# A change to a kernel

A Trainium2 kernel in Tile. Each change is traced through the code before it is run; then its result is given, and at the end why.

## The inputs

The reference program's inputs, by name, type and shape:

~~~text
x: float32 [16, 1024, 256]
adj: int32 [1024, 1024]
L0_gnn_mlp1_w: float32 [256, 512]
L0_gnn_mlp1_b: float32 [512]
L0_gnn_mlp2_w: float32 [512, 256]
L0_gnn_mlp2_b: float32 [256]
L0_gnn_W_fc: float32 [512, 512]
L0_gnn_a_fc: float32 [1024, 1]
L0_gnn_W_hand: float32 [256, 256]
L0_gnn_a_hand: float32 [512, 1]
L1_gnn_W: float32 [256, 256]
L1_gnn_a: float32 [512, 1]
~~~

## The kernel

This version passes the check below. Parts that the changes do not touch are left out, as marked.

~~~python
from contextlib import ExitStack
import concourse.bass as bass
import concourse.tile as tile
from concourse import mybir
from concourse._compat import with_exitstack
from concourse.masks import make_identity
F32 = mybir.dt.float32
BF16 = mybir.dt.bfloat16
I32 = mybir.dt.int32
U8 = mybir.dt.uint8
AF = mybir.ActivationFunctionType
OP = mybir.AluOpType
AX = mybir.AxisListType
PSUM = bass.MemoryType.PSUM
P = 128
HALF = 512
BIG = 1.0e30
EPS = 1e-5
SLOPE_A = 0.2
SLOPE_B = 0.01
from functools import partial
SPREAD = 60.0
W_MIN = 1.0e-27
D_MIN = 1.0e-7
@with_exitstack
def fast_path(ctx: ExitStack, tc: tile.TileContext, alarm, x, adj, w1, b1, w2, b2, w_fc, a_fc,
              w_hand, a_hand, w_l1, a_l1, out):
    nc = tc.nc
    NB, N, F = x.shape
    H = w1.shape[1]
    NT = N // P
    FC = F // P
    HC = H // P
    NH = N // HALF
    TH = HALF // P
    R = H + 2
    K = H + 1
    const = ctx.enter_context(tc.tile_pool(name="const", bufs=1))
    big = ctx.enter_context(tc.tile_pool(name="big", bufs=1))
    work = ctx.enter_context(tc.tile_pool(name="work", bufs=2))
    small = ctx.enter_context(tc.tile_pool(name="small", bufs=3))
    psum = ctx.enter_context(tc.tile_pool(name="psum", bufs=1, space=PSUM))
    dram = ctx.enter_context(tc.tile_pool(name="dram", bufs=1, space=bass.MemoryType.DRAM))
    def mm_psum(name):
        return psum.tile([P, HALF], F32, tag="mm", name=name, bufs=4)
    def tr_psum(name):
        return psum.tile([P, HALF], F32, tag="tr", name=name, bufs=2)
    def bc_psum(name):
        return psum.tile([P, NH * HALF], F32, tag="bc", name=name, bufs=1)
    def load_x(b, name):
        xt = big.tile([P, NT, F], F32, tag="x", name=f"{name}_{b}", bufs=3)
        src = x[b].rearrange("(t p) f -> p t f", p=P)
        for part in ((slice(0, TH), slice(TH, NT)) if name == "xn" and b == 0 else (slice(0, NT),)):
            nc.sync.dma_start(xt[:, part], src[:, part])
        return xt
    x_first = load_x(0, "xn")
    ident = const.tile([P, P], F32, name="ident")
    make_identity(nc, ident)
    ident16 = const.tile([P, P], BF16, name="ident16")
    nc.vector.tensor_copy(ident16, ident)
    power = const.tile([P, NT], F32, name="power")
    nc.vector.memset(power, -0.5)
    neg1 = const.tile([P, 1], F32, name="neg1")
    nc.vector.memset(neg1, -1.0)
    upto = const.tile([P, P], F32, name="upto")
# ... lines 66 to 68 left out
    after = const.tile([P, P], F32, name="after")
    nc.vector.tensor_scalar(after, upto, -1.0, 1.0, op0=OP.mult, op1=OP.add)
    w1_sb = const.tile([P, FC, H], F32, name="w1_sb")
    nc.sync.dma_start(w1_sb, w1.rearrange("(c p) h -> p c h", p=P))
    b1_sb = const.tile([P, HC], F32, name="b1_sb")
    nc.sync.dma_start(b1_sb, b1.rearrange("(c p) -> p c", p=P))
    b2_sb = const.tile([P, FC], F32, name="b2_sb")
    nc.sync.dma_start(b2_sb, b2.rearrange("(c p) -> p c", p=P))
    def broadcast_rows(src, n):
        return bass.AP(tensor=src.tensor, offset=src.offset, ap=[[0, P], [1, n]])
    def attention_weight(src, vec, kc, fo, parts, name):
# ... lines 80 to 82 left out
        t = const.tile([P, kc, parts, per + extra], F32, name=name)
# ... lines 84 to 87 left out
        a_bc = big.tile([P, 2, fo], F32, tag="seq" if parts == 2 else "hm", name=name + "_a",
# ... lines 89 to 91 left out
    def weight_columns(t, a_bc, kc, fo, parts):
        per = fo // parts
        lo = 0 if parts == 2 else 2
        for s in range(2):
            col = t[:, :, s, per] if parts == 2 else t[:, :, 0, s]
            for c in range(kc):
                acc = small.tile([P, 2], F32, tag="wacc", name="wacc")
                for g in range(parts):
                    junk = work.tile([P, K], F32, tag="part", name="wjunk")
# ... lines 101 to 110 left out
    for lo, n, tag, bufs in ((0, 4, "resT", 2), (4, 2, "onat", 1), (6, 2, "x", 3)):
        if tag == "x":
            x_second = load_x(1, "xn")
        a_t = big.tile([P, n, N], I32, tag=tag, name=f"adj_{lo}", bufs=bufs)
        nc.sync.dma_start(a_t, adj[lo * P:(lo + n) * P, :].rearrange("(t p) n -> p t n", p=P))
        adj_sb += [a_t[:, t, :] for t in range(n)]
    w2_sb = const.tile([P, HC, F], F32, name="w2_sb")
# ... lines 118 to 120 left out
    ones = const.tile([P, 1], F32, name="ones")
    nc.vector.memset(ones, 1.0)
    b2_less = const.tile([P, FC], F32, name="b2_less")
    def less_columns():
        for c in range(FC):
            ps = tr_psum(f"b2_ps_{c}")
            for kc in range(HC):
                nc.tensor.matmul(ps[:, 0:1], lhsT=w2_sb[:, kc, c * P:(c + 1) * P], rhs=ones,
                                 start=(kc == 0), stop=(kc == HC - 1))
            nc.vector.tensor_sub(b2_less[:, c:c + 1], b2_sb[:, c:c + 1], ps[:, 0:1])
    sorted_d = [nc.dram_tensor(f"sorted{k}", [N, R], F32, kind="Internal").ap() for k in range(2)]
    fine_d = [dram.tile([N + 1, 2 * K], F32, name=f"fine{k}") for k in range(2)]
    coarse_d = [dram.tile([P + 1, 2 * K], F32, name=f"coarse{k}") for k in range(2)]
    row_d = {s: [dram.tile([1, N], F32, name=f"row_{s}{k}") for k in range(2)] for s in "rb"}
    zero = work.tile([1, K], F32, tag="carry", name="zero", bufs=2)
# ... lines 136 to 140 left out
    edge = const.tile([P, NT, N], U8, name="edge")
    wrong = const.tile([P, 2, NT], F32, name="wrong")
    trouble = const.tile([P, 2], F32, name="trouble")
    nc.vector.memset(trouble, 0.0)
    def build_masks(t):
        a_t = adj_sb[t]
        valid = work.tile([P, N], BF16, tag="part", name=f"valid_{t}")
        count = small.tile([P, 1], F32, tag="count", name=f"count_{t}")
        nc.vector.tensor_scalar(valid, a_t, 0.0, None, op0=OP.is_gt, op1=OP.add, accum_out=count)
        junk = work.tile([P, N], U8, tag="junk", name=f"low_{t}", bufs=1)
# ... lines 151 to 153 left out
        pt = psum.tile([P, NT, P], BF16, tag="tr", name=f"mask_ps_{t}", bufs=2)
# ... lines 155 to 159 left out
    PAIR = 2 * P
    NQ = N // PAIR
    ATT = 8
    def at(lo, hi, steps):
        for i, step in enumerate(steps):
            table.append((lo + (hi - lo) * i / len(steps), len(table), step))
    def wait_for(later, earlier, reason):
        tc.add_manual_dep(later.ins, earlier.ins.name,
                          mybir.DependencyInfo(mybir.DependencyClass.Sync,
                                               mybir.DependencyReason.DATA), reason=reason)
    def cols(t2d, first=0, n=None):
        n = t2d.shape[1] if n is None else n
        return [t2d[:, first + u:first + u + 1] for u in range(n)]
    def row_broadcast(dst, col):
        for u in range(len(col)):
            nc.tensor.transpose(dst[:, u * P:(u + 1) * P], col[u].to_broadcast([P, P]), ident)
    def send_row(dst, col):
        nc.sync.dma_start(dst.rearrange("o (u i) -> i (o u)", i=P), col)
    class Norm:
        def __init__(self, get_x, b, which):
            self.get_x, self.name = get_x, f"{which}_{b}"
            self.mv = self.hT = None
            self.hn = {}
        def stats(self, t):
            if self.mv is None:
                self.mv = small.tile([P, NT, nc.vector.BN_AGGR_DIM], F32, tag="mv",
                                     name=f"mv{self.name}")
                self.rstd = small.tile([P, NT], F32, tag="rstd", name=f"rstd{self.name}")
            st = small.tile([P, nc.vector.BN_STATS_DIM], F32, tag="stats", name="stats")
            nc.vector.bn_stats(st, self.get_x()[:, t, :])
            nc.vector.bn_aggr(self.mv[:, t, :], st)
        def root(self, h):
            r = self.rstd[:, h * TH:(h + 1) * TH]
            nc.gpsimd.tensor_scalar_add(r, self.mv[:, h * TH:(h + 1) * TH, 1], EPS)
            nc.gpsimd.tensor_tensor(r, r, power[:, :TH], OP.pow)
        def center(self, t):
            hn = self.hn[t] = work.tile([P, F], F32, tag="hn", name=f"hn{self.name}_{t}", bufs=TH)
            nc.vector.tensor_scalar(hn, self.get_x()[:, t, :], self.mv[:, t, 0:1],
                                    self.rstd[:, t:t + 1], op0=OP.subtract, op1=OP.mult)
        def turn(self, t):
            h, u = divmod(t, TH)
            if self.hT is None:
                self.hT = big.tile([P, FC, N], F32, tag="hT", name=f"hT{self.name}", bufs=2)
# ... lines 203 to 211 left out
        def stats_steps(self, h):
            return [partial(self.stats, t) for t in tiles(h)] + [partial(self.root, h)]
        def turn_at(self, t0, h, ahead=2.5):
            at(t0 - ahead, t0 - ahead + 1.6, [partial(self.center, t) for t in tiles(h)])
            at(t0, t0 + 0.1, [partial(self.turn, t) for t in tiles(h)])
    def half(h):
        return slice(h * TH, (h + 1) * TH)
    def tiles(h):
        return range(h * TH, (h + 1) * TH)
    class Masked:
        ONES = 1
        def __init__(self, get_hT, w_sb, slope, b, which):
            self.get_hT, self.w_sb, self.slope, self.name = get_hT, w_sb, slope, f"{which}_{b}"
            self.b = b
            self.hm = None
            self.att = {}
            self.out = {}
        def project(self, t):
            if self.hm is None:
                self.hm = big.tile([P, NT, 2 + F + 2], F32, tag="hm", name=f"hm{self.name}",
                                   bufs=2)
                for i in range(self.ONES):
                    nc.gpsimd.memset(self.hm[:, :, 2 + F + i], (1.0, -1.0)[i])
            ps = mm_psum(f"p{self.name}_{t}")
            hT = self.get_hT()
            for c in range(FC):
                nc.tensor.matmul(ps[:, :2 + F], lhsT=hT[:, c, t * P:(t + 1) * P],
                                 rhs=self.w_sb[:, c, 0, :], start=(c == 0), stop=(c == FC - 1))
            nc.scalar.copy(self.hm[:, t, :2 + F], ps[:, :2 + F])
        def extremes(self):
            f2 = self.hm[:, :, 1]
            self.ext = small.tile([P, 2], F32, tag="ext", name=f"ext{self.name}")
            nc.vector.tensor_reduce(self.ext[:, 0:1], f2, AX.X, OP.max)
            nc.vector.tensor_reduce(self.ext[:, 1:2], f2, AX.X, OP.min)
        def vectors(self):
# ... lines 247 to 250 left out
            top = small.tile([P, 4], F32, tag="top", name=f"top{self.name}")
            nc.vector.tensor_reduce(top[:, 0:1], ext_ps[:, :P], AX.X, OP.max)
            g = small.tile([P, NT], F32, tag="g", name=f"g{self.name}")
# ... lines 254 to 258 left out
            self.qwd = qwd = small.tile([P, 3, NT], F32, tag="qwd", name=f"qwd{self.name}")
# ... lines 260 to 264 left out
        def send(self):
            send_row(row_d["b"][self.b % 2], self.qwd[:, 0, :])
        def row(self, sent=False):
            self.rows = work.tile([P, N], F32, tag="rows", name=f"rows{self.name}")
            if sent:
                nc.sync.dma_start(self.rows, row_d["b"][self.b % 2].to_broadcast([P, N]))
            else:
                rows_ps = bc_psum(f"rowsps{self.name}")
                row_broadcast(rows_ps, cols(self.qwd[:, 0, :]))
                nc.scalar.copy(self.rows, rows_ps)
        def scale(self, j):
            h = self.hm[:, j, 2:2 + F + self.ONES]
            nc.scalar.activation(h, h, AF.Copy, scale=self.qwd[:, 2, j:j + 1])
        def weight(self, q, j):
            a_t = big.tile([P, PAIR], F32, tag="att", name=f"att{self.name}_{q}_{j}", bufs=ATT)
            nc.vector.scalar_tensor_tensor(a_t, self.rows[:, q * PAIR:(q + 1) * PAIR],
                                           self.qwd[:, 1, j:j + 1],
                                           edge[:, j, q * PAIR:(q + 1) * PAIR], op0=OP.max,
                                           op1=OP.mult)
            self.att[q, j] = a_t
        def product(self, q, j):
            for t in (2 * q, 2 * q + 1):
                if j == 0:
                    self.out[t] = mm_psum(f"o{self.name}_{t}")
                nc.tensor.matmul(self.out[t][:, :F + self.ONES],
                                 lhsT=self.att[q, j][:, (t % 2) * P:(t % 2 + 1) * P],
                                 rhs=self.hm[:, j, 2:2 + F + self.ONES], start=(j == 0),
                                 stop=(j == NT - 1))
    class Gnn0(Masked):
        ONES = 2
        beside_gathers = False
        def finish(self, t):
            ps, name = self.out[t], f"{self.name}_{t}"
            rec = small.tile([P, 2], F32, tag="rec2", name=f"rec{name}")
            nc.vector.reciprocal(rec, ps[:, F:F + 2])
            e = work.tile([P, F], F32, tag="e2", name=f"e{name}", bufs=3)
            pos = work.tile([P, F], F32, tag="e1", name=f"pos{name}")
            nc.scalar.activation(e, ps[:, :F], AF.Relu, scale=rec[:, 1:2])
            nc.scalar.activation(pos, ps[:, :F], AF.Relu, scale=rec[:, 0:1])
            self.out[t] = e, pos
        def combine(self, t, o_nat):
            e, pos = self.out[t]
            nc.scalar.activation(e, e, AF.Exp, scale=-1.0)
            nc.scalar.activation(e, e, AF.Exp, bias=neg1)
            adder = nc.vector if self.beside_gathers else nc.gpsimd
            adder.tensor_add(pos, pos, o_nat[:, t, :])
            adder.tensor_add(e, e, pos)
            self.out[t] = e
        def update(self, t, xt):
            nc.vector.scalar_tensor_tensor(xt[:, t, :], self.out[t], 0.0, xt[:, t, :], op0=OP.max,
                                           op1=OP.add)
    class Gnn1(Masked):
        def finish(self, t):
            ps = self.out[t]
            rec = small.tile([P, 1], F32, tag="rec1", name=f"rec{self.name}_{t}")
            nc.vector.reciprocal(rec, ps[:, F:F + 1])
            r = work.tile([P, F], F32, tag="e1", name=f"r{self.name}_{t}")
            nc.scalar.activation(r, ps[:, :F], AF.Relu, scale=rec)
            self.out[t] = r
        def update(self, t, xt):
            nc.vector.tensor_add(xt[:, t, :], xt[:, t, :], self.out[t])
        def store(self, h, xt, b):
            nc.sync.dma_start(out[b, h * HALF:(h + 1) * HALF, :].rearrange("(t p) f -> p t f", p=P),
                              xt[:, h * TH:(h + 1) * TH, :])
    class Dense:
        def __init__(self, b):
            self.b = b
            self.resT = self.h_nat = self.oT = self.o_nat = None
            self.hps = {}
            self.writers, self.readers = [], []
            self.parts = {}
            self.got = {}
            self.dens = {}
            self.att = {}
            self.split = b == 0
        def mlp1(self, h, c, hT):
            if self.resT is None:
                self.resT = big.tile([P, HC, N], F32, tag="resT", name=f"resT_{self.b}", bufs=2)
            ps = mm_psum(f"m1_{self.b}_{h}_{c}")
            for kc in range(FC):
                nc.tensor.matmul(ps, lhsT=w1_sb[:, kc, c * P:(c + 1) * P],
                                 rhs=hT[:, kc, h * HALF:(h + 1) * HALF],
                                 start=(kc == 0), stop=(kc == FC - 1))
            nc.scalar.activation(self.resT[:, c, h * HALF:(h + 1) * HALF], ps, AF.Relu,
                                 bias=b1_sb[:, c:c + 1])
        def project(self, t, g):
            if self.h_nat is None:
                self.h_nat = big.tile([P, NT, 2, F + 1], F32, tag="seq", name=f"hnat_{self.b}",
                                      bufs=2)
                self.fs = small.tile([P, 2, NT], F32, tag="fs", name=f"fs_{self.b}")
# ... lines 355 to 362 left out
        def columns(self):
            nc.vector.tensor_copy(self.fs[:, 1, :], self.h_nat[:, :, 1, F])
            self.ext = small.tile([P, 1], F32, tag="extd", name=f"extd_{self.b}")
            nc.vector.tensor_reduce(self.ext, self.fs[:, 1, :], AX.X, OP.max)
        def send(self):
            send_row(row_d["r"][self.b % 2], self.fs[:, 1, :])
        def row(self, sent=False):
            self.r2 = work.tile([P, N], F32, tag="rows", name=f"r2_{self.b}")
            if sent:
                nc.sync.dma_start(self.r2, row_d["r"][self.b % 2].to_broadcast([P, N]))
            else:
                r2_ps = bc_psum(f"r2ps_{self.b}")
                row_broadcast(r2_ps, cols(self.fs[:, 1, :]))
                nc.scalar.copy(self.r2, r2_ps)
        def highest(self):
# ... lines 378 to 380 left out
            self.top = small.tile([P, 3], F32, tag="topd", name=f"topd_{b}")
# ... lines 382 to 385 left out
            self.ranks = small.tile([P, 3, NT], F32, tag="rank", name=f"rank_{b}")
            nc.gpsimd.memset(self.ranks[:, 0, :], 0.0)
            self.place = small.tile([P, NT], I32, tag="place", name=f"place_{b}")
            self.signs = small.tile([P, NT], F32, tag="signs", name=f"signs_{b}")
        def rank(self, t):
            r2, rank = self.r2, self.ranks
            s = self.fs[:, 1, t:t + 1]
            junk = work.tile([P, N], U8, tag="junk", name=f"junk_{self.b}_{t}", bufs=1)
# ... lines 394 to 404 left out
        def scatter(self, t):
            made = nc.gpsimd.indirect_dma_start(
                out=sorted_d[self.b % 2],
                out_offset=bass.IndirectOffsetOnAxis(ap=self.place[:, t:t + 1], axis=0),
                in_=self.h_nat[:, t].rearrange("p g f -> p (g f)"), in_offset=None)
            if self.b >= 2:
                for reader in dense[self.b - 2].readers:
                    wait_for(made, reader, "the buffer is read")
            for other in self.writers:
                tc.declare_no_dep(made.ins, other.ins, query=mybir.DependencyQuery.ANY_SYNC,
                                  reason="distinct rows")
            self.writers.append(made)
        def query(self):
            f1 = self.fs[:, 0, :]
            self.q = small.tile([P, NT], F32, tag="qd", name=f"qd_{self.b}")
            nc.vector.tensor_scalar(self.q, f1, self.top[:, 0:1], 0.0, op0=OP.add, op1=OP.max)
            nc.scalar.activation(self.q, self.q, AF.Exp, scale=SLOPE_A - 1.0)
        def sign(self, t):
            junk = work.tile([P, N], mybir.dt.int8, tag="junk2", name=f"junk2_{self.b}_{t}",
                             bufs=1)
            nc.scalar.activation(junk, self.r2, AF.Sign, bias=self.fs[:, 0, t:t + 1],
                                 accum_out=self.signs[:, t:t + 1])
        def count(self):
            self.k = k = small.tile([P, 2, NT], I32, tag="k", name=f"k_{self.b}")
            some = slice(TH if self.split else 0, NT)
            nc.vector.tensor_scalar(k[:, 0, some], self.signs[:, some], -0.5, N / 2, op0=OP.mult,
                                    op1=OP.add)
            nc.vector.tensor_scalar(k[:, 1, some], k[:, 0, some], 3, None,
                                    op0=OP.arith_shift_right)
        def read_sorted(self):
            if self.split:
                self.xs = [big.tile([P, TH, R], F32, tag=tag, name=f"xs_{self.b}_{h}", bufs=bufs)
                           for h, (tag, bufs) in enumerate((("onat", 1), ("x", 3)))]
            else:
                xs = big.tile([P, NT, R], F32, tag="seq", name=f"xs_{self.b}", bufs=2)
# ... lines 440 to 447 left out
        def sums_begin(self):
            b = self.b
            self.bd = small.tile([P, 2, NT], F32, tag="bd", name=f"bd_{b}")
            if self.split:
                self.tt = [big.tile([P, TH, K], F32, tag="hm", name=f"tt_{b}_{h}", bufs=2)
                           for h in range(2)]
            else:
                tt = big.tile([P, NT, K], F32, tag="seq", name=f"tt_{b}", bufs=2)
                self.tt = [tt[:, half(h), :] for h in range(2)]
                self.tt_all = tt
            self.all_t = work.tile([P, K], F32, tag="part", name=f"all_{b}")
            nc.gpsimd.memset(self.tt[0][:, 0, :], 0.0)
        def sums_weights(self, h):
            f2 = self.xs[h][:, :, K]
            nc.scalar.activation(self.bd[:, 1, half(h)], f2, AF.Exp, bias=self.top[:, 2:3],
                                 scale=SLOPE_A)
            nc.scalar.activation(self.bd[:, 0, half(h)], f2, AF.Exp, bias=self.top[:, 1:2],
                                 scale=1.0)
        def sum_before(self, r):
            row, bd = self.xs[r // TH][:, r % TH, :K], self.bd[:, 1, r:r + 1]
            tt = [self.tt[u // TH][:, u % TH, :] for u in range(NT)] + [self.all_t]
            if r == 0:
                nc.vector.tensor_scalar(tt[1], row, bd, None, op0=OP.mult)
            else:
                nc.vector.scalar_tensor_tensor(tt[r + 1], row, bd, tt[r], op0=OP.mult, op1=OP.add)
        def write_table(self, s):
            dst = fine_d[self.b % 2][:N, s * K:(s + 1) * K].rearrange("(p r) f -> p r f", p=P)
            if self.split:
                for h, part in enumerate(self.xs if s else self.tt):
                    nc.sync.dma_start(dst[:, half(h)], part[:, :, :K])
            else:
                nc.sync.dma_start(dst, self.xs_all[:, :, :K] if s else self.tt_all)
        def sum_behind(self, r):
            rows = [self.xs[u // TH][:, u % TH, :K] for u in range(NT)]
            bd = self.bd[:, 0, r:r + 1]
            if r == NT - 1:
                nc.vector.tensor_scalar(rows[r], rows[r], bd, None, op0=OP.mult)
            else:
                nc.vector.scalar_tensor_tensor(rows[r], rows[r], bd, rows[r + 1], op0=OP.mult,
                                               op1=OP.add)
        def carry(self, s):
            lhsT, total = ((upto, self.all_t), (after, self.xs[0][:, 0, :]))[s]
            carry = work.tile([P, K], F32, tag="carry", name=f"carry_{self.b}_{s}", bufs=2)
            for lo, n in ((0, F + 1), (F + 1, F)):
                ps = mm_psum(f"carry_{self.b}_{s}_{lo}")
                nc.tensor.matmul(ps[:, :n], lhsT=lhsT, rhs=total[:, lo:lo + n], start=True,
                                 stop=True)
                nc.scalar.copy(carry[:, lo:lo + n], ps[:, :n])
            coarse = coarse_d[self.b % 2]
            nc.sync.dma_start(coarse[:P, K:] if s else coarse[1:P + 1, :K], carry)
        def gather(self, h, coarse, u):
            if h not in self.got:
                n, tag = (2, "hm") if self.split else (TH, "seq")
                self.got[h] = [big.tile([P, n, 2 * K], F32, tag=tag, name=f"got_{self.b}_{h}_{i}",
# ... lines 502 to 510 left out
        def share(self, h):
            den = self.dens[h] = small.tile([P, 2, TH], F32, tag="den", name=f"den_{self.b}_{h}")
            n = TH // len(self.got[h])
            for i, got in enumerate(self.got[h]):
                qh = self.q[:, h * TH + i * n:h * TH + (i + 1) * n]
                d = den[:, :, i * n:(i + 1) * n]
                nc.vector.tensor_mul(d[:, 0, :], got[:, :, F], qh)
                nc.vector.tensor_add(d[:, 0, :], d[:, 0, :], got[:, :, K + F])
                nc.vector.reciprocal(d[:, 0, :], d[:, 0, :])
                nc.vector.tensor_mul(d[:, 1, :], d[:, 0, :], qh)
        def mean(self, h, u):
            n = TH // len(self.got[h])
            got, den = self.got[h][u // n][:, u % n, :], self.dens[h]
            name = f"{self.b}_{h}_{u}"
            part = work.tile([P, K], F32, tag="part", name=f"part_{name}")
            nc.scalar.activation(part, got[:, :K], AF.Copy, scale=den[:, 1, u:u + 1])
            hp = self.hps[h, u] = work.tile([P, K], F32, tag="hp", name=f"hp_{name}", bufs=TH)
            nc.vector.scalar_tensor_tensor(hp, got[:, K:], den[:, 0, u:u + 1], part,
                                           op0=OP.mult, op1=OP.add)
        def vectors(self):
            f2 = self.fs[:, 1, :]
            bd = self.bd_nodes = small.tile([P, 2, NT], F32, tag="bd", name=f"bdn_{self.b}")
            nc.scalar.activation(bd[:, 0, :], f2, AF.Exp, bias=self.top[:, 1:2])
            nc.scalar.activation(bd[:, 1, :], f2, AF.Exp, bias=self.top[:, 2:3], scale=SLOPE_A)
        def query_row(self):
            q_ps = bc_psum(f"qps_{self.b}")
            row_broadcast(q_ps, cols(self.q))
            self.rows = work.tile([P, N], F32, tag="rows", name=f"rowsd_{self.b}")
            nc.scalar.copy(self.rows, q_ps)
        def weight(self, q, j):
            bd = self.bd_nodes
            a_t = self.att[q, j] = big.tile([P, PAIR], F32, tag="att",
                                            name=f"attd_{self.b}_{q}_{j}", bufs=ATT)
            nc.vector.tensor_scalar(a_t, self.rows[:, q * PAIR:(q + 1) * PAIR],
                                    bd[:, 1, j:j + 1], bd[:, 0, j:j + 1],
                                    op0=OP.mult, op1=OP.max)
        def product(self, t, j):
            for g in range(2):
                if j == 0:
                    self.parts[t, g] = mm_psum(f"od_{self.b}_{t}_{g}")
                nc.tensor.matmul(self.parts[t, g][:, :F + 1],
                                 lhsT=self.att[t // 2, j][:, (t % 2) * P:(t % 2 + 1) * P],
                                 rhs=self.h_nat[:, j, g, :], start=(j == 0), stop=(j == NT - 1))
        def product_mean(self, t):
            a, b = self.parts[t, 0], self.parts[t, 1]
            rec = small.tile([P, 1], F32, tag="rec1", name=f"recd_{self.b}_{t}")
            nc.vector.reciprocal(rec, a[:, F:F + 1])
            hp = self.hps[divmod(t, TH)] = work.tile([P, K], F32, tag="hp",
                                                     name=f"hpd_{self.b}_{t}", bufs=TH)
            nc.scalar.activation(hp[:, :F + 1], a[:, :F + 1], AF.Copy, scale=rec)
            nc.vector.tensor_scalar(hp[:, F + 1:], b[:, :F], rec, None, op0=OP.mult)
        def merge(self, h, c):
            ps = tr_psum(f"hpT_{self.b}_{h}_{c}")
            lo = c * P + (c >= HC // 2)
            for u in range(TH):
                nc.tensor.transpose(ps[:, u * P:(u + 1) * P], self.hps[h, u][:, lo:lo + P], ident)
            e = work.tile([P, HALF], F32, tag="e2", name=f"e_{self.b}_{h}_{c}", bufs=3)
            nc.vector.tensor_scalar_min(e, ps, 0.0)
            nc.scalar.activation(e, e, AF.Exp)
            nc.scalar.activation(e, e, AF.Exp, bias=neg1)
            self.parts[h, c] = ps, e
        def merge_end(self, h, c):
            ps, e = self.parts.pop((h, c))
            dst = self.resT[:, c, h * HALF:(h + 1) * HALF]
            nc.vector.scalar_tensor_tensor(e, ps, 0.0, e, op0=OP.max, op1=OP.add)
            nc.gpsimd.tensor_add(dst, dst, e)
        def mlp2(self, h, c):
            if self.oT is None:
                self.oT = big.tile([P, FC, N], F32, tag="hT", name=f"oT_{self.b}", bufs=2)
            ps = mm_psum(f"m2_{self.b}_{h}_{c}")
            for kc in range(HC):
                nc.tensor.matmul(ps, lhsT=w2_sb[:, kc, c * P:(c + 1) * P],
                                 rhs=self.resT[:, kc, h * HALF:(h + 1) * HALF],
                                 start=(kc == 0), stop=(kc == HC - 1))
            nc.scalar.activation(self.oT[:, c, h * HALF:(h + 1) * HALF], ps, AF.Relu,
                                 bias=b2_less[:, c:c + 1])
        def natural(self, q):
            if self.o_nat is None:
                self.o_nat = big.tile([P, NT, F], F32, tag="onat", name=f"onat_{self.b}", bufs=1)
            ps = tr_psum(f"on_{self.b}_{q}")
            for u in range(2):
                for c in range(FC):
                    t = 2 * q + u
                    nc.tensor.transpose(ps[:, u * F + c * P:u * F + (c + 1) * P],
                                        self.oT[:, c, t * P:(t + 1) * P], ident)
            nc.scalar.activation(self.o_nat[:, 2 * q:2 * q + 2, :],
                                 ps.rearrange("p (u f) -> p u f", u=2), AF.Identity, bias=neg1)
    PERIOD = 142.0
    BETWEEN = (86.0, 88.3, 90.6, 92.9, 94.7, 96.4, 97.5, 99.5)
    xn = {0: x_first, 1: x_second}
    xs = {}
    norm1, norm2, dense, gnn0, gnn1 = {}, {}, {}, {}, {}
    def load_first(b):
        xn[b] = load_x(b, "xn")
    def load_again(b):
        xs[b] = load_x(b, "x")
    for b in range(NB):
        dense[b] = Dense(b)
        norm1[b] = Norm(lambda b=b: xn[b], b, 0)
        norm2[b] = Norm(lambda b=b: xs[b], b, 1)
        gnn0[b] = Gnn0(lambda b=b: dense[b].oT, wh_sb, SLOPE_A, b, "a")
        gnn1[b] = Gnn1(lambda b=b: norm2[b].hT, wl_sb, SLOPE_B, b, "b")
    gnn0[0].beside_gathers = True
    def each(f, *ranges):
        out = [()]
        for r in ranges:
            out = [o + (i,) for o in out for i in r]
        return [partial(f, *o) for o in out]
    def first_norm(t0, b):
        n = norm1[b]
        lo = t0 - (62 if b == 2 else 29.5)
        at(lo, lo + 1, n.stats_steps(0))
        at(t0 - 13, t0 - 9, n.stats_steps(1))
        n.turn_at(t0 - (14.5 if b == 2 else 22), 0, 4)
        n.turn_at(t0 + 0.2, 1, 4)
    def mlp_steps(b):
        d = dense[b]
        return [lambda h=h, c=c: d.mlp1(h, c, norm1[b].hT) for h in range(NH) for c in range(HC)]
    def first_mlp(t0, b):
        steps = mlp_steps(b)
        at(t0 + 0.7, t0 + 8, steps[:HC])
        lo = t0 + (39.3 if b == 2 else 78.1)
        at(lo, lo + 7, steps[HC:])
    def dense_rows(t0, b):
        for t in range(NT):
            at(t0 + BETWEEN[t], t0 + BETWEEN[t], [partial(dense[b].project, t, 1)])
    def dense_begin(t0, b):
        d = dense[b]
        at(t0 - 38.5, t0 - 38.5, [d.columns, d.send, partial(d.row, True)])
        at(t0 - 31.5, t0 - 31.5, [d.highest])
        at(t0 - 28, t0 - 12, each(d.rank, range(NT)))
        at(t0 - 33, t0 - 30.5, [partial(d.project, t, 0) for t in range(2)])
        at(t0 - 21, t0 - 8, [partial(d.project, t, 0) for t in range(2, NT)])
        scatters(d, t0 - 18.5, t0 - 4.5)
        at(t0 - 6, t0 - 6, [d.query])
        at(t0 - 4, t0 - 4, [d.read_sorted])
    def scatters(d, lo, hi):
        scatter_steps.append(d.scatter)
        at(lo, hi, each(scatter_steps[-1], range(NT)))
    def dense_sums(t0, b):
        d = dense[b]
        at(t0 - 3, t0 - 3, [d.sums_begin])
        at(t0 + 8.5, t0 + 28, each(d.sign, range(NT)))
        for h in range(2):
            at(t0 + 6.5 + 4 * h, t0 + 6.5 + 4 * h, [partial(d.sums_weights, h)])
            at(t0 + 7.5 + 5 * h, t0 + 12.5 + 5 * h, each(d.sum_before, tiles(h)))
        at(t0 + 18, t0 + 18, [partial(d.write_table, 0)])
        at(t0 + 18, t0 + 32, each(d.sum_behind, range(NT - 1, -1, -1)))
        at(t0 + 32, t0 + 32, [partial(d.write_table, 1)])
        at(t0 + 33, t0 + 33, [d.count])
        at(t0 + 50.5, t0 + 50.5, each(d.carry, range(2)))
    def gathers(d, h, lo, hi):
        at(lo, lo + 4, each(d.gather, [h], [0], range(TH)))
        at(hi, hi + 7, each(d.gather, [h], [1], range(TH)))
    def dense_end(t0, b):
        d = dense[b]
        late = 10 * last(b)
        for h in range(NH):
            lo = t0 + late + 78 + 13.4 * h
            at(lo, lo, [partial(d.share, h)])
            lo = t0 + late + 78.2 + 14 * h
            at(lo, lo + 1.5, each(d.mean, [h], range(TH)))
            merges(t0 + late + 85 + 13.2 * h, d, h)
        second_mlp(t0, b)
    def merges(lo, d, h):
        at(lo, lo + 9.2, each(d.merge, [h], range(HC)))
        at(lo + 2.5, lo + 11.7, each(d.merge_end, [h], range(HC)))
    def second_mlp(t0, b, after=0):
        d, m = dense[b], gnn0[b]
        for i, lo in enumerate((102.5, 104.8, 113, 116.5)):
            lo += t0 + 10 * last(b)
            at(lo, lo, [partial(d.mlp2, i // FC, i % FC)])
        t0 += after
        at(t0 + 135, t0 + 142, each(m.project, range(NT)))
        at(t0 + 141.9, t0 + 141.9, [m.extremes])
    def weights(m, q, lo, hi):
        at(lo, hi, each(m.weight, [q], range(NT)))
    def masked_first(t0, b):
        m, n = gnn0[b], norm2[b]
        at(t0 + 1, t0 + 1, [m.vectors])
        at(t0 + 4, t0 + 4, [m.row])
        at(t0 + 4.5, t0 + 10, each(m.scale, range(NT)))
        weights(m, 0, t0 + 5.5, t0 + 10)
        at(t0 + 3, t0 + 3, [partial(load_again, b)])
        at(t0 + 4.5, t0 + 11, each(dense[b].natural, range(NT // 2)))
        at(t0 + 11, t0 + 39, each(m.product, range(NQ), range(NT)))
        for q in range(1, NQ):
            weights(m, q, t0 + 5.5 + 7 * q, t0 + 12 + 7 * q)
        for t in range(NT):
            lo = t0 + 18.2 + 7 * (t // 2) + 0.6 * (t % 2)
            at(lo, lo, [partial(m.finish, t)])
            at(lo + 1.2, lo + 1.2, [lambda t=t: m.combine(t, dense[b].o_nat)])
            at(lo + 5.2, lo + 5.2, [lambda t=t: m.update(t, xs[b])])
            at(lo + (6.2 if last(b) or b == 0 else 9), lo + (6.2 if last(b) or b == 0 else 9), [partial(n.stats, t)])
        at(t0 + 36, t0 + 36, [partial(n.root, 0)])
        lo = t0 + (46.5 if last(b) or b == 0 else 51)
        at(lo, lo, [partial(n.root, 1)])
    def last(b, n=1):
        return b >= NB - n
    def second_norm(t0, b):
        n, m = norm2[b], gnn1[b]
        if last(b):
            n.turn_at(t0 + 46.5, 0)
            n.turn_at(t0 + 49, 1, 1.6)
            lo = t0 + 50
        elif b == 0:
            n.turn_at(t0 + 47, 0)
            n.turn_at(t0 + 50.5, 1, 1.6)
            lo = t0 + 47.2
        else:
            n.turn_at(t0 + 53.3, 0)
            n.turn_at(t0 + 67.3, 1)
            lo = t0 + 71
        at(lo, lo + 7, each(m.project, range(NT)))
        at(lo + 7.5, lo + 7.5, [m.extremes])
        if last(b, 2):
            at(lo + 7.8, lo + 7.8, [m.vectors])
            at(lo + 8.2, lo + 8.2, [m.row])
            at(lo + 8.3, lo + 9.5, each(m.scale, range(NT)))
        else:
            at(lo + 11, lo + 11, [m.vectors, m.send])
            at(lo + 40, lo + 52, each(m.scale, range(NT)))
            at(base_of(b + 1) + 28.5, base_of(b + 1) + 28.5, [partial(m.row, True)])
    def masked_second(parts, b):
        m = gnn1[b]
        for q, lo in enumerate(parts):
            at(lo, lo + 7, each(m.product, [q], range(NT)))
            weights(m, q, lo - 5.5, lo - 0.1)
            for u in range(2):
                t = 2 * q + u
                end = lo + 7.2 + 0.6 * u
                at(end, end, [partial(m.finish, t)])
                at(end + 1.5, end + 1.5, [lambda t=t: m.update(t, xs[b])])
            if q % 2:
                end = lo + 10
                at(end, end, [lambda h=q // 2: m.store(h, xs[b], b)])
    SHORT = 28.0
    def base_of(b):
        return b * PERIOD - SHORT * (b > 0)
    START = -168.0
    n, d = norm1[0], dense[0]
    at(START + 6, START + 11, n.stats_steps(0) + n.stats_steps(1))
    n.turn_at(START + 12, 0, 2)
    n.turn_at(START + 14, 1, 1.7)
    at(START + 14.1, START + 14.1, [wfc_columns])
    at(START + 14.2, START + 32, mlp_steps(0))
    at(START + 25, START + 50, each(build_masks, range(NT)))
    at(START + 33, START + 50, each(d.project, range(NT), [1]))
    n = norm1[1]
    at(START + 40, START + 44, n.stats_steps(0) + n.stats_steps(1))
    n.turn_at(START + 64, 0, 18)
    n.turn_at(START + 66, 1, 1.7)
    at(START + 50.5, START + 64, each(d.project, range(NT), [0]))
    at(START + 51.5, START + 51.5, [d.columns])
    at(START + 54.2, START + 54.2, [d.row, d.highest])
    at(START + 54.5, START + 71, each(d.rank, range(NT)))
    scatters(d, START + 56.5, START + 73)
    at(START + 71, START + 71, [d.query])
    at(START + 71.5, START + 71.5, [d.vectors])
    at(START + 72.6, START + 72.6, [d.query_row])
    at(START + 74, START + 74, [d.read_sorted])
    at(START + 66.6, START + 80, mlp_steps(1))
    at(START + 72, START + 76, [wh_columns, wl_columns])
    at(START + 74.5, START + 74.5, [d.sums_begin])
    at(START + 71.2, START + 80, each(d.sign, tiles(1)))
    at(START + 80, START + 94, each(dense[1].project, range(NT), [1]))
    at(START + 76, START + 82, each(d.weight, [0], range(NT)))
    for h in range(2):
        at(START + 82 + 3 * h, START + 82 + 3 * h, [partial(d.sums_weights, h)])
        at(START + 83 + 4 * h, START + 87 + 4 * h, each(d.sum_before, tiles(h)))
    at(START + 91, START + 91, [partial(d.write_table, 0)])
    at(START + 91, START + 98, each(d.sum_behind, range(NT - 1, -1, -1)))
    at(START + 98, START + 98, [partial(d.write_table, 1)])
# ... lines 784 to 807 left out
    at(START + 147, START + 147, [e.sums_begin])
    at(START + 144, START + 158, each(e.sign, range(NT)))
    for h in range(2):
        at(START + 150 + 3 * h, START + 150 + 3 * h, [partial(e.sums_weights, h)])
# ... lines 812 to 847 left out
    with tc.manual_schedule(engines={engine.PE, engine.DVE, engine.Activation, engine.SP}):
        for _, _, step in sorted(table, key=lambda entry: entry[:2]):
# ... lines 850 to 853 left out
            for ins in traced[n:]:
# ... lines 855 to 861 left out
                for other in before:
                    tc.add_manual_dep(ins, other.name,
# ... lines 864 to 875 left out
def general_path(ctx: ExitStack, tc: tile.TileContext, x, adj, w1, b1, w2, b2, w_fc, a_fc,
                  w_hand, a_hand, w_l1, a_l1, out):
    nc = tc.nc
    NB, N, F = x.shape
    H = w1.shape[1]
    NT = N // P
    FC = F // P
    HC = H // P
    NH = N // HALF
    TH = HALF // P
    const = ctx.enter_context(tc.tile_pool(name="const", bufs=1))
    big = ctx.enter_context(tc.tile_pool(name="big", bufs=1))
    work = ctx.enter_context(tc.tile_pool(name="work", bufs=2))
    small = ctx.enter_context(tc.tile_pool(name="small", bufs=3))
    psum = ctx.enter_context(tc.tile_pool(name="psum", bufs=1, space=PSUM))
    def mm_psum(name):
        return psum.tile([P, HALF], F32, tag="mm", name=name, bufs=4)
    def tr_psum(name):
        return psum.tile([P, HALF], F32, tag="tr", name=name, bufs=2)
    def bc_psum(name):
        return psum.tile([P, NH, HALF], F32, tag="bc", name=name, bufs=1)
    def load_x(b):
        xt = big.tile([P, NT, F], F32, tag="x", name=f"x_{b}", bufs=2)
        nc.sync.dma_start(xt, x[b].rearrange("(t p) f -> p t f", p=P))
        return xt
    x_next = load_x(0)
    ident = const.tile([P, P], F32, name="ident")
    make_identity(nc, ident)
    ident16 = const.tile([P, P], BF16, name="ident16")
    nc.vector.tensor_copy(ident16, ident)
    ones = const.tile([P, 1], F32, name="ones")
    nc.vector.memset(ones, 1.0)
    power = const.tile([P, NT], F32, name="power")
    nc.vector.memset(power, -0.5)
    neg1 = const.tile([P, 1], F32, name="neg1")
    nc.vector.memset(neg1, -1.0)
    w1_sb = const.tile([P, FC, H], F32, name="w1_sb")
    nc.sync.dma_start(w1_sb, w1.rearrange("(c p) h -> p c h", p=P))
    b1_sb = const.tile([P, HC], F32, name="b1_sb")
    nc.sync.dma_start(b1_sb, b1.rearrange("(c p) -> p c", p=P))
    b2_sb = const.tile([P, FC], F32, name="b2_sb")
    nc.sync.dma_start(b2_sb, b2.rearrange("(c p) -> p c", p=P))
    def broadcast_rows(src, n):
        return bass.AP(tensor=src.tensor, offset=src.offset, ap=[[0, P], [1, n]])
    def attention_weight(src, vec, kc, fo, parts, first, name):
        per = fo // parts
        t = const.tile([P, kc, parts, per + first], F32, name=name)
# ... lines 923 to 926 left out
        a_bc = big.tile([P, 2, fo], F32, tag="hnat", name=name + "_a", bufs=1)
        nc.sync.dma_start(a_bc.rearrange("p s f -> p (s f)"), broadcast_rows(vec, 2 * fo))
        for s in range(2):
            col = t[:, :, s, 0] if parts == 2 else t[:, :, 0, s]
            for c in range(kc):
                acc = small.tile([P, 2], F32, tag="wacc", name="wacc")
                for g in range(parts):
                    junk = work.tile([P, HALF], F32, tag="w", name="wjunk")
# ... lines 935 to 944 left out
    w2_sb = const.tile([P, HC, F], F32, name="w2_sb")
# ... lines 946 to 948 left out
    valid = [const.tile([P, NT, N], U8, name=f"valid{k}") for k in range(2)]
    masked = [const.tile([P, NT, N], U8, name=f"masked{k}") for k in range(2)]
    empty = [const.tile([P, NT], F32, name=f"empty{k}") for k in range(2)]
    def build_masks(t):
        for h in range(NH):
            a_t = work.tile([P, HALF], I32, tag="w", name="adj_t")
# ... lines 955 to 958 left out
        for k in range(2):
            some = small.tile([P, 1], F32, tag="some", name="some")
# ... lines 961 to 963 left out
            miss = work.tile([P, N], BF16, tag="e1", name="miss")
            nc.vector.tensor_scalar(miss, valid[k][:, t, :], 0.0, some, op0=OP.is_equal,
                                    op1=OP.mult)
            pt = psum.tile([P, NT, P], BF16, tag="tr", name="mask_ps", bufs=2)
# ... lines 968 to 970 left out
    def norm_transpose(xt, b, which):
        stats = small.tile([P, NT, nc.vector.BN_STATS_DIM], F32, tag="stats", name="stats")
        mv = small.tile([P, NT, nc.vector.BN_AGGR_DIM], F32, tag="mv", name="mv")
# ... lines 974 to 976 left out
        rstd = small.tile([P, NT], F32, tag="rstd", name="rstd")
        nc.gpsimd.tensor_scalar_add(rstd, mv[:, :, 1], EPS)
        nc.gpsimd.tensor_tensor(rstd, rstd, power, OP.pow)
        hT = big.tile([P, FC, N], F32, tag="hT", name=f"hT{which}_{b}", bufs=2)
        for h in range(NH):
            ps = [tr_psum(f"nt{which}_{b}_{h}_{c}") for c in range(FC)]
            for u in range(TH):
                t = h * TH + u
                hn = work.tile([P, F], F32, tag="hn", name=f"hn{which}_{b}_{t}")
# ... lines 986 to 992 left out
    def row_broadcast(dst, col):
        for u in range(len(col)):
            nc.tensor.transpose(dst[:, u * P:(u + 1) * P], col[u].to_broadcast([P, P]), ident)
    def cols(t2d, first=0, n=None):
        n = t2d.shape[1] if n is None else n
        return [t2d[:, first + u:first + u + 1] for u in range(n)]
    def dense_attention(h_nat, b, resT):
# ... lines 1000 to 1003 left out
        top = small.tile([P, 3], F32, tag="top", name=f"top_{b}")
# ... lines 1005 to 1007 left out
        bd = small.tile([P, 2, NT], F32, tag="bd", name=f"bd_{b}")
        nc.scalar.activation(bd[:, 0, :], f2, AF.Exp, bias=top[:, 1:2], scale=1.0)
        nc.scalar.activation(bd[:, 1, :], f2, AF.Exp, bias=top[:, 2:3], scale=SLOPE_A)
        s = small.tile([P, NT], F32, tag="s", name=f"s_{b}")
        nc.vector.tensor_scalar(s, f1, top[:, 0:1], None, op0=OP.add)
        m = small.tile([P, NT], F32, tag="m", name=f"m_{b}")
        nc.vector.scalar_tensor_tensor(m, s, SLOPE_A, s, op0=OP.mult, op1=OP.max)
        ac = small.tile([P, 2, NT], F32, tag="ac", name=f"ac_{b}")
# ... lines 1016 to 1018 left out
        for h in range(NH):
# ... lines 1020 to 1022 left out
            rows = work.tile([P, 2, HALF], F32, tag="rows", name=f"rowsd_{b}_{h}")
            nc.scalar.copy(rows, rows_ps)
            att = []
            part = work.tile([P, HALF], F32, tag="part", name=f"part_{b}_{h}", bufs=1)
            for j in range(NT):
                w = work.tile([P, HALF], F32, tag="w", name=f"wd_{b}_{h}_{j}")
                nc.scalar.activation(w, rows[:, 1, :], AF.Copy, scale=bd[:, 1, j:j + 1])
                a_t = big.tile([P, HALF], F32, tag="att", name=f"attd_{b}_{h}_{j}", bufs=16)
# ... lines 1031 to 1038 left out
            def products(c):
                accs[c] = mm_psum(f"acc_{b}_{h}_{c}")
                lo = 1 + (c % 2) * P
                for j in range(NT):
                    nc.tensor.matmul(accs[c], lhsT=h_nat[:, j, c // 2, lo:lo + P], rhs=att[j],
                                     start=(j == 0), stop=(j == NT - 1))
# ... lines 1045 to 1049 left out
            rec = small.tile([P, TH], F32, tag="rec", name=f"rec_{b}_{h}")
# ... lines 1051 to 1053 left out
            inv = work.tile([P, HALF], F32, tag="inv", name=f"inv_{b}_{h}", bufs=1)
            nc.scalar.copy(inv, inv_ps)
            for c in range(HC):
# ... lines 1057 to 1059 left out
                hp = work.tile([P, HALF], F32, tag="e1", name=f"hp_{b}_{h}_{c}")
                nc.vector.tensor_mul(hp, accs[c], inv)
                e = work.tile([P, HALF], F32, tag="e2", name=f"e_{b}_{h}_{c}")
# ... lines 1063 to 1067 left out
    def project(hT, w_sb, kc, name):
        t_out = big.tile([P, NT, 2 + F + 1], F32, tag="hm", name=name, bufs=1)
        nc.gpsimd.memset(t_out[:, :, 2 + F:], 1.0)
        for t in range(NT):
            ps = mm_psum(f"{name}_{t}")
            for c in range(kc):
                nc.tensor.matmul(ps[:, :2 + F], lhsT=hT[:, c, t * P:(t + 1) * P],
                                 rhs=w_sb[:, c, 0, :], start=(c == 0), stop=(c == kc - 1))
            nc.scalar.copy(t_out[:, t, :2 + F], ps[:, :2 + F])
        return t_out
    def masked_attention(hm, k, slope, name, finish):
# ... lines 1079 to 1082 left out
        lift = small.tile([P, 2], F32, tag="lift", name=f"lift_{name}")
        nc.vector.tensor_reduce(lift[:, 0:1], r2f, AX.X, OP.min)
        nc.vector.tensor_scalar(lift[:, 1:2], lift[:, 0:1], -1.0, 1.0, op0=OP.mult, op1=OP.add)
        g = work.tile([P, N], F32, tag="g", name=f"g_{name}", bufs=1)
        nc.scalar.activation(g, r2f, AF.Identity, bias=lift[:, 1:2])
        mx = small.tile([P, NT], F32, tag="mx", name=f"mx_{name}")
        for t in range(NT):
            junk = work.tile([P, N], BF16, tag="junk", name=f"junk_{name}_{t}", bufs=1)
            nc.vector.tensor_tensor_reduce(junk, valid[k][:, t, :], g, 1.0, 0.0, OP.mult, OP.max,
                                           accum_out=mx[:, t:t + 1])
        s = small.tile([P, NT], F32, tag="s", name=f"sm_{name}")
        nc.vector.scalar_tensor_tensor(s, mx, lift[:, 1:2], empty[k], op0=OP.subtract, op1=OP.add)
        nc.vector.tensor_add(s, s, f1)
        m = small.tile([P, NT], F32, tag="m", name=f"mm_{name}")
        nc.vector.scalar_tensor_tensor(m, s, slope, s, op0=OP.mult, op1=OP.max)
        uv = small.tile([P, 2, NT], F32, tag="ac", name=f"uv_{name}")
        nc.vector.tensor_sub(uv[:, 0, :], f1, m)
        nc.vector.scalar_tensor_tensor(uv[:, 1, :], f1, slope, m, op0=OP.mult, op1=OP.subtract)
        sf2 = small.tile([P, NT], F32, tag="sf2", name=f"sf2_{name}")
        nc.vector.tensor_scalar_mul(sf2, f2, slope)
        for h in range(NH):
# ... lines 1104 to 1106 left out
            rows = work.tile([P, 2, HALF], F32, tag="rows", name=f"rows_{name}_{h}")
            nc.scalar.copy(rows, rows_ps)
            att = []
            for j in range(NT):
                w = work.tile([P, HALF], F32, tag="w", name=f"w_{name}_{h}_{j}")
                nc.scalar.activation(w, rows[:, 1, :], AF.Identity, bias=sf2[:, j:j + 1])
                a_t = big.tile([P, HALF], F32, tag="att", name=f"att_{name}_{h}_{j}", bufs=16)
# ... lines 1114 to 1125 left out
    def mlp1(hT, b):
        resT = big.tile([P, HC, N], F32, tag="resT", name=f"resT_{b}", bufs=1)
        for h in range(NH):
            for c in range(HC):
                ps = mm_psum(f"m1_{b}_{h}_{c}")
                for kc in range(FC):
                    nc.tensor.matmul(ps, lhsT=w1_sb[:, kc, c * P:(c + 1) * P],
                                     rhs=hT[:, kc, h * HALF:(h + 1) * HALF],
                                     start=(kc == 0), stop=(kc == FC - 1))
                nc.scalar.activation(resT[:, c, h * HALF:(h + 1) * HALF], ps, AF.Relu,
                                     bias=b1_sb[:, c:c + 1])
        return resT
    def fc_tile(b):
        return big.tile([P, NT, 2, F + 1], F32, tag="hnat", name=f"hnat_{b}", bufs=1)
    def project_fc(resT, h_nat, b, tiles):
        for t in tiles:
            for g in range(2):
                ps = mm_psum(f"h_{b}_{t}_{g}")
                for kc in range(HC):
                    nc.tensor.matmul(ps[:, :F + 1], lhsT=resT[:, kc, t * P:(t + 1) * P],
                                     rhs=wfc_sb[:, kc, g, :], start=(kc == 0), stop=(kc == HC - 1))
                nc.scalar.copy(h_nat[:, t, g, :], ps[:, :F + 1])
    def mlp2(resT, b):
        oT = big.tile([P, FC, N], F32, tag="hT", name=f"oT_{b}", bufs=2)
# ... lines 1150 to 1159 left out
        o_nat = big.tile([P, NT, F], F32, tag="onat", name=f"onat_{b}", bufs=1)
# ... lines 1161 to 1170 left out
    def finish_gnn0(xt, o_nat, b):
        def finish(t, ps):
            rec = small.tile([P, 1], F32, tag="rec1", name=f"rec0_{b}_{t}")
            nc.vector.reciprocal(rec, ps[:, F:F + 1])
            e = work.tile([P, F], F32, tag="e2", name=f"e0_{b}_{t}")
            nc.vector.tensor_scalar(e, ps[:, :F], rec, 0.0, op0=OP.mult, op1=OP.min)
            pos = work.tile([P, F], F32, tag="e1", name=f"pos_{b}_{t}")
            nc.scalar.activation(pos, ps[:, :F], AF.Relu, scale=rec)
            nc.scalar.activation(e, e, AF.Exp)
            nc.scalar.activation(e, e, AF.Exp, bias=neg1)
            nc.gpsimd.tensor_add(pos, pos, o_nat[:, t, :])
            nc.gpsimd.tensor_add(e, e, pos)
            nc.vector.scalar_tensor_tensor(xt[:, t, :], e, 0.0, xt[:, t, :], op0=OP.max, op1=OP.add)
        return finish
    def finish_gnn1(xt, b):
        def finish(t, ps):
            rec = small.tile([P, 1], F32, tag="rec1", name=f"rec1_{b}_{t}")
            nc.vector.reciprocal(rec, ps[:, F:F + 1])
            r = work.tile([P, F], F32, tag="e1", name=f"r_{b}_{t}")
            nc.scalar.activation(r, ps[:, :F], AF.Relu, scale=rec)
            nc.gpsimd.tensor_add(xt[:, t, :], xt[:, t, :], r)
            if t % TH == TH - 1:
                t0 = t - TH + 1
                nc.sync.dma_start(out[b, t0 * P:(t + 1) * P, :].rearrange("(t p) f -> p t f", p=P),
                                  xt[:, t0:t + 1, :])
        return finish
# ... lines 1197 to 1218 left out
def two_layer_gat(tc, *args):
    nc = tc.nc
    with tc.tile_pool(name="alarm", bufs=1) as pool:
        alarm = pool.tile([1, 1], I32, name="alarm")
        fast_path(tc, alarm, *args)
        with tc.If(nc.values_load(alarm[0:1, 0:1], min_val=0, max_val=1,
                                  skip_runtime_bounds_check_because="it is 0 or 1") > 0):
            general_path(tc, *args)
_INS = ['x', 'adj', 'L0_gnn_mlp1_w', 'L0_gnn_mlp1_b', 'L0_gnn_mlp2_w', 'L0_gnn_mlp2_b',
        'L0_gnn_W_fc', 'L0_gnn_a_fc', 'L0_gnn_W_hand', 'L0_gnn_a_hand', 'L1_gnn_W', 'L1_gnn_a']
def kernel(**inputs):
# ... lines 1230 to 1234 left out
    for name in _INS:
        a = _np.ascontiguousarray(inputs[name])
        arrays[f"in_{name}_dram"] = a
        args.append(nc.dram_tensor(f"in_{name}_dram", a.shape, mybir.dt.from_np(a.dtype),
                                   kind="ExternalInput").ap())
    args.append(nc.dram_tensor("out_0_dram", inputs['x'].shape, F32, kind="ExternalOutput").ap())
# ... lines 1241 to 1245 left out
~~~

## The check

Each version is built for the chip and then run in the instruction-level simulator with its race detector on. The run must end, and the outputs must be finite and agree with the reference within bounds. A version can fail by a data race, a semaphore race, a deadlock, NaN or inf, wrong values, a read of memory that it has not written, or a refusal by the build. The simulator fills memory that was never written with NaN and refuses most reads of bytes that still belong to an earlier tile. Tile gives a tile its slot at its first write; tiles of one tag take their slots in the order in which the code first writes them, while other ready work may be reordered; a deadlock over slots is found when the kernel is built. The race detector takes semaphore waits and drains, with what follows from them, as order. Queue order serves between TensorE's matmuls and transposes, except in the row-tile case below; on another engine it does not order a compute instruction's write after an earlier compute instruction's read, whatever the distance. It also counts as data races, when nothing orders them, two engines on one PSUM bank and 32-partition quadrant, reads included; two matmuls from different row tiles of one tiling mode into one bank and quadrant; and two Pool instructions in which different Q7 cores both read or both write the same 16 partitions, the cores being counted from each operand's start partition. A wait on an engine's compute instruction covers its earlier compute instructions. Most reads of SBUF or PSUM bytes last written under another tensor's name are refused, padding included.

## Change 1, to the kernel above

~~~diff
--- before.py
+++ after.py
@@ -650,7 +650,7 @@
     def dense_sums(t0, b):
         d = dense[b]
         at(t0 - 3, t0 - 3, [d.sums_begin])
-        at(t0 + 8.5, t0 + 28, each(d.sign, range(NT)))
+        at(t0 - 24, t0 - 6, each(d.sign, range(NT)))
         for h in range(2):
             at(t0 + 6.5 + 4 * h, t0 + 6.5 + 4 * h, [partial(d.sums_weights, h)])
             at(t0 + 7.5 + 5 * h, t0 + 12.5 + 5 * h, each(d.sum_before, tiles(h)))
~~~

### Trace

1. The diff has one hunk, in `dense_sums`. The eight `d.sign` steps move from `t0 + 8.5 .. t0 + 28` to `t0 - 24 .. t0 - 6`. Each is one Activation instruction that reads `self.r2` (tag "rows", 2 slots) and `self.fs[:, 0, t]`. It writes `junk` (tag "junk2", 1 slot) and `self.signs[:, t]` (tag "signs", 3 slots). No shape, tag, semaphore or PSUM bank changes, and only the position in the traced order moves.

2. Times from `lo + (hi - lo) * i / len(steps)`: sign 0 to 7 now stand at t0-24, -21.75, -19.5, -17.25, -15, -12.75, -10.5 and -8.25. The table is sorted by time, then by insertion.

3. Do the Python attributes exist by then? `d.row` at t0-38.5 makes `self.r2`. `d.highest` at t0-31.5 runs `self.signs = small.tile(...)`. The first sign is at t0-24, so both objects exist. The calls to `dense_begin` and `dense_sums` for the later batches are left out. `sums_begin` at t0-3 reads no xs, but `sums_weights` at t0+6.5 needs `self.xs` from `read_sorted` at t0-4, which fits one shared t0 for both functions.

4. Is r2 written before sign 0? `row(True)` DMAs `row_d["r"]` into `self.r2` at t0-38.5, traced before the sign. `rank`, which also takes `self.r2`, already starts at t0-28. Tile tracks the read after the DMA write and emits the wait, so sign 0 sees landed data.

5. Is `fs[:, 0, t]` written before sign t? `columns` fills only `fs[:, 1, :]`, so column 0 has to come from `project(t, 0)`, whose deciding lines are left out. Projections 0 and 1 stand at t0-33 and -31.75. Projections 2 to 7 run from -21 in steps of 13/6: -21, -18.83, -16.67, -14.5, -12.33, -10.17. By pairs: t=2 is -21 against -19.5; t=3 is -18.83 against -17.25; t=4 is -16.67 against -15; t=5 is -14.5 against -12.75; t=6 is -12.33 against -10.5; t=7 is -10.17 against -8.25. Every sign follows its own projection by at least 1.5.

6. Could column 0 be filled only after the last projection, in a batch? `scatter(2)` at t0-15 sends `h_nat[:, 2]`, before `project(7, 0)` at -10.17. `share` later divides by `got[:, :, F]`, the place in group 0 that would hold the f1 column, so that place must already hold the weight one in tile 2 when it is scattered. This points to f1 being taken out tile by tile. The sign's operand is also only column t, `bias=self.fs[:, 0, t:t + 1]`, so writes for later tiles touch other bytes. No printed line contradicts this.

7. Does anything change signs, fs or r2 between the new and the old place? `query` at t0-6 reads `fs[:, 0, :]` and writes `self.q`. `vectors` and `columns` write no signs. `count` at t0+33 reads `self.signs[:, some]` into k, still after all signs. The values are the same.

8. Slots of "rows": r2 is taken at t0-38.5, the Gnn0 row at `t0 + 4`, and a Gnn1 row at `base_of(b + 1) + 28.5`. First writes keep their order. The last reader of r2 moves from about t0+25.6 to t0-8.25, so a slot that waited for r2 is released earlier. No reader of another tile moves behind a later allocation, so no cycle appears.

9. "junk2" has one slot. Batch 1 signs (`e.sign`) run at START+144..158, that is -24..-10. With t0 one base per batch, later groups are at least 114 apart and do not interleave. All writers are Activation, and Tile orders the reuse of the slot. "signs" has 3 slots, each tile first written after its `highest` and last read in `count`; its life grows from t0+8.5 back to t0-24, still one or two alive. That closes too.

10. Could Activation now block on something later? The sign needs the r2 DMA and the fs column, both traced earlier, while Activation copies for projections 2 to 7 come before the matching signs. Every added wait points backward in the traced order. The printed `tc.add_manual_dep` adds manual dependencies for some instructions, which the left-out lines from 850 to 861 choose, and nothing printed ties them to signs.

11. Operands are unchanged: an SBUF input, a [P,1] bias and SBUF outputs, with no bank touched. The riskiest access is sign 2 reading `fs[:, 0, 2:3]` at t0-19.5. It is closed by `at(t0 - 21, t0 - 8, [partial(d.project, t, 0) for t in range(2, NT)])`, whose first entry is at t0-21. The forecast is a pass.

Verdict before the run: it passes the check (chance of passing: 91 in 100).

### Result

The version passed the check.

## Why change 1 passed

A near version read memory that it had not written, or went out of bounds:

~~~text
RuntimeError: Attempt to read data for sbuf tensor fs_2_2041 (id: 366) accessed memory that's uninitialized
~~~

From that version to this one:

~~~diff
--- before.py
+++ after.py
@@ -651,5 +651,5 @@
         d = dense[b]
         at(t0 - 3, t0 - 3, [d.sums_begin])
-        at(t0 - 28, t0 - 8, each(d.sign, range(NT)))
+        at(t0 - 24, t0 - 6, each(d.sign, range(NT)))
         for h in range(2):
             at(t0 + 6.5 + 4 * h, t0 + 6.5 + 4 * h, [partial(d.sums_weights, h)])
~~~

The move could most easily break between `d.project(t, 0)` and `d.sign(t)`. The sign reads `bias=self.fs[:, 0, t:t + 1]`, and `columns` fills only `fs[:, 1, :]`. Projections 2 to 7 come from `at(t0 - 21, t0 - 8, ...)`: t0-21, -18.83, -16.67, -14.5, -12.33, -10.17.

With `at(t0 - 24, t0 - 6, ...)` signs 2 to 7 stand at -19.5, -17.25, -15, -12.75, -10.5, -8.25, each at least 1.5 later than its own projection.

In the near version, `t0 - 28, t0 - 8` put signs 2 to 7 at -23, -20.5, -18, -15.5, -13, -10.5. All six were traced before the projection of the same tile; signs 0 and 1 were not. The message names `fs_2_2041`, the fs tile of batch 2, as uninitialized. Sign 2 is likely the first such read.

The deciding rule comes from the code and the message. The table is emitted in sorted time order, so a reader traced before its writer has no write to wait for. The line that writes `fs[:, 0, t]` is left out of `project`, but the message agrees with it being filled tile by tile there.

On a chip. No chip run of this version is shown, and a pass in the simulator leaves that open.

The trace in hindsight. The forecast was right. Step 5 decided it by comparing each sign with its own projection; the recounted smallest gap is 1.5, at tile 2. Steps 5 and 6 rested on left-out lines of `project`; the inference of a per-tile write of column 0 is supported by the near version's message together with this pass. Steps 3 and 9 rested on left-out calls that give the later batches their t0, and step 10 on the left-out dependency lines; the pass shows that these cause no failure in the check.

To carry over. When a group of steps is moved earlier in a time table, compute each step's time against the step that writes its own column, for every index, because the two groups advance at different rates and both ends may look safe.
